# A change to a kernel

A Trainium2 kernel in raw Bass. Each change is traced through the code before it is run; then its result is given, and at the end why.

## The inputs

From the reference program:

~~~python
kernel_name = 'mk_macaron_d4_jaxref_r8_46a4c3'
~~~

The reference program's inputs, by name, type and shape:

~~~text
L0_attn_x: float32 [2, 1024, 128]
L0_attn_log_A: float32 [128]
L0_attn_B_w: float32 [128, 128]
L0_attn_B_b: float32 [128]
L0_attn_C_w: float32 [128, 128]
L0_attn_C_b: float32 [128]
L0_ffn_cn_w1: float32 [128, 128]
L0_ffn_cn_b1: float32 [128]
L0_ffn_cn_w2: float32 [128, 64]
L0_ffn_cn_b2: float32 [64]
L0_ffn_cn_w3: float32 [64, 32]
L0_ffn_cn_b3: float32 [32]
L0_ffn_cn_w4: float32 [32, 1]
L0_ffn_cn_b4: float32 [1]
L0_ffn_gc_w1: float32 [128, 64]
L0_ffn_gc_b1: float32 [64]
L0_ffn_gc_w2: float32 [64, 32]
L0_ffn_gc_b2: float32 [32]
L0_ffn_gc_w3: float32 [32, 1]
L0_ffn_gc_b3: float32 [1]
L0_ffn_adaptive_range: float32 [1]
L1_attn_Wq: float32 [128, 128]
L1_attn_bq: float32 [128]
L1_attn_Wk: float32 [128, 128]
L1_attn_bk: float32 [128]
L1_attn_Wv: float32 [128, 128]
L1_attn_bv: float32 [128]
L1_attn_Wo: float32 [128, 128]
L1_attn_bo: float32 [128]
L1_ffn_router_w: float32 [128, 8]
L1_ffn_up_w: float32 [7, 128, 512]
L1_ffn_gate_w: float32 [7, 128, 512]
L1_ffn_down_w: float32 [7, 512, 128]
L1_ffn_shared_up_w: float32 [128, 512]
L1_ffn_shared_gate_w: float32 [128, 512]
L1_ffn_shared_down_w: float32 [512, 128]
L2_attn_norm_w: float32 [128]
L2_attn_norm_b: float32 [128]
L2_attn_qkv_w: float32 [384, 128]
L2_attn_qkv_b: float32 [384]
L2_attn_proj_w: float32 [128, 128]
L2_attn_proj_b: float32 [128]
L2_ffn_w1_w: float32 [512, 128]
L2_ffn_w1_s: float32 [512]
L2_ffn_w2_w: float32 [512, 128]
L2_ffn_w2_s: float32 [512]
L2_ffn_h1_w: float32 [512, 512]
L2_ffn_h1_s: float32 [512]
L2_ffn_h2_w: float32 [512, 512]
L2_ffn_h2_s: float32 [512]
L2_ffn_w3_w: float32 [128, 512]
L2_ffn_w3_s: float32 [128]
L3_attn_norm1_w: float32 [128]
L3_attn_norm2_w: float32 [128]
L3_attn_g_wq: float32 [128, 128]
L3_attn_g_kv_down: float32 [128, 32]
L3_attn_g_k_up: float32 [32, 32]
L3_attn_g_v_up: float32 [32, 32]
L3_attn_g_wo: float32 [128, 128]
L3_attn_l_wq: float32 [128, 128]
L3_attn_l_wk: float32 [128, 32]
L3_attn_l_wv: float32 [128, 32]
L3_attn_l_wo: float32 [128, 128]
L3_ffn_Wg: float32 [128, 32]
L3_ffn_W1: float32 [32, 128, 64]
L3_ffn_W2: float32 [32, 64, 128]
L3_ffn_W3: float32 [32, 128, 64]
L3_ffn_Ws1: float32 [128, 128]
L3_ffn_Ws2: float32 [128, 128]
L3_ffn_Ws3: float32 [128, 128]
~~~

## The kernel

This version passes the check below. Parts that the changes do not touch are left out, as marked.

~~~python
from contextlib import ExitStack
import numpy as np
import concourse.bass as bass
from concourse import mybir
ALU = mybir.AluOpType
ACT = mybir.ActivationFunctionType
AX = mybir.AxisListType
F32 = mybir.dt.float32
BF16 = mybir.dt.bfloat16
U16 = mybir.dt.uint16
I32 = mybir.dt.int32
P = 128
D = 128
# ... lines 14 to 17 left out
NC = N // CH
TPC = CH // P
# ... lines 20 to 53 left out
    def chain(self, ins):
        self.after(self.did(ins))
class Core:
    def __init__(self, nc, ctx):
        self.nc, self.ctx = nc, ctx
# ... lines 59 to 71 left out
        self.psum = ctx.enter_context(nc.psum_tensor("psum", [P, 8, CH], F32))
    def sb(self, ctx, name, shape, dt=F32):
        return ctx.enter_context(self.nc.sbuf_tensor(name, shape, dt))
# ... lines 75 to 93 left out
class LayerNorm:
    BANKS = (6, 7)
    def __init__(self, core, ctx, tag, banks=BANKS, ahead=0, call=None):
# ... lines 97 to 109 left out
    def join(self, v, c):
        if self.call is None:
            return
        k = self.k
        v.wait_ge(k.routed_in[c], 16 * (self.call + 1))
        tiles = slice(TPC * c, TPC * (c + 1))
        v.tensor_tensor(k.x[:, tiles, :], k.x[:, tiles, :], k.routed[:, tiles, :], ALU.add).then_inc(self.joined, 1)
# ... lines 117 to 126 left out
    def normalise(self, v, c):
        k = self.k
        v.wait_ge(self.var_ready, TPC * (c + 1 - self.ahead))
        v.wait_ge(self.rstd_ready, c + 1 - self.ahead)
        for t in range(TPC * c, TPC * (c + 1)):
            v.tensor_scalar(k.xn[:, t, :], k.x[:, t, :], k.meanvar[:, t, 0:1], k.rstd[:, t:t + 1],
                            ALU.subtract, ALU.mult).then_inc(self.xn_ready, 1)
# ... lines 134 to 147 left out
    def tensor(self, pe, c):
        k = self.k
        if c >= 2:
            pe.wait_ge(self.xnT_ready, c - 1)
        for t in range(TPC):
            if c >= self.ahead:
                pe.wait_ge(self.xn_ready, TPC * (c - self.ahead) + t + 1)
            ins = pe.transpose(k.psum[:, self.banks[c % len(self.banks)], t * P:(t + 1) * P], k.xn[:, TPC * c + t, :], k.c("ident"))
        ins.then_inc(self.turned, 1)
# ... lines 157 to 160 left out
class Ahead:
    def __init__(self, core, ctx, tag, src, dst, behind=None, rms_eps=None, grow=None, eps=LN_EPS):
        self.k, self.src, self.dst, self.behind, self.rms_eps = core, src, dst, behind, rms_eps
        self.grow, self.eps = grow, eps
        if rms_eps:
            self.square = core.sb(ctx, tag + "square", [P, NT])
# ... lines 167 to 182 left out
    def normalise(self, v, c):
        k = self.k
        v.wait_ge(self.var_ready, TPC * (c + 1))
        v.wait_ge(self.rstd_ready, c + 1)
        for t in range(TPC * c, TPC * (c + 1)):
            if self.rms_eps:
                ins = v.tensor_scalar(self.dst[:, t, :], self.src[:, t, :], k.rstd[:, t:t + 1], None, ALU.mult)
            else:
                ins = v.tensor_scalar(self.dst[:, t, :], self.src[:, t, :], k.meanvar[:, t, 0:1], k.rstd[:, t:t + 1], ALU.subtract, ALU.mult)
            ins.then_inc(self.xn_ready, 1)
    def pool(self, g, c):
# ... lines 194 to 197 left out
        if self.rms_eps:
            mean = k.meanvar[:, a:b, 0]
            g.tensor_tensor(self.square[:, a:b], mean, mean, ALU.mult).then_inc(self.square_step, 1)
            g.wait_ge(self.square_step, 2 * c + 1)
            g.tensor_tensor(self.square[:, a:b], self.square[:, a:b], var, ALU.add).then_inc(self.square_step, 1)
# ... lines 203 to 210 left out
class FrontNorm:
    def __init__(self, core, ctx, tag, on_scalar=False, places=PLACES):
# ... lines 213 to 248 left out
    def vector(self, v, p):
# ... lines 250 to 252 left out
        for t in self.tiles(p):
            v.tensor_scalar(k.xn[:, t, :], k.x[:, t, :], k.meanvar[:, t, 0:1], k.rstd[:, t:t + 1],
                            ALU.subtract, ALU.mult).then_inc(self.xn_ready, 1)
    def scalar(self, act, p):
        k = self.k
        act.wait_ge(self.rstd_ready, p + 1)
        for t in self.tiles(p):
            act.activation(k.xn[:, t, :], k.x[:, t, :], ACT.Identity, bias=self.minus[:, t:t + 1],
                           scale=k.rstd[:, t:t + 1]).then_inc(self.xn_ready, 1)
    def turn(self, pe, p, bank):
        k = self.k
        for i, t in enumerate(self.tiles(p)):
            pe.wait_ge(self.xn_ready, TPC * p + i + 1)
            ins = pe.transpose(k.psum[:, bank, i * P:(i + 1) * P], k.xn[:, t, :], k.c("ident"))
        ins.then_inc(self.turned, 1)
# ... lines 268 to 299 left out
def front_stage(core, w0, w0_in, w0_rest, first, later, tag):
    nc = core.nc
    CYCLES = 3
    PAIRS = NC // 2
# ... lines 304 to 312 left out
    with ExitStack() as ctx:
# ... lines 314 to 394 left out
        def _(v):
# ... lines 396 to 399 left out
            def numbers():
                v.wait_ge(core.const_in, 16)
                s.chain(v.tensor_reduce(behind[:, :], core.c("earlier"), AX.X, ALU.add))
                v.tensor_scalar(core.xn_row[:, :, D], core.c("block_start")[:, 0:NT], behind[:, 0:1], float(P), ALU.subtract, ALU.add).then_inc(core.numbered, 1)
                v.tensor_scalar(core.spare[:, :], core.c("block_start"), behind[:, 0:1], float(N + 2 * P - 1), ALU.subtract, ALU.add).then_inc(core.numbered, 1)
# ... lines 405 to 417 left out
            def part_sum(call, p):
                v.wait_ge(norms[2 * call].xnT_ready, p + 1)
                v.tensor_reduce(ctx_sum[:, p:p + 1], out(p), AX.X, ALU.add).then_inc(sum_ready, 1)
# ... lines 421 to 439 left out
            def join(call, p):
                v.wait_ge(back, call * NC + p + 1)
                v.scalar_tensor_tensor(x_of(p), core.psum[:, TAIL_BANK[p], :], 0.5, x_of(p), ALU.mult, ALU.add).then_inc(joined, 1)
# ... lines 443 to 548 left out
        def _(pe):
# ... lines 550 to 561 left out
            def layer3(cyc, q):
                a, _ = L0_COLS["cn_w3"]
                pe.wait_ge(hid2_ready, cyc * PAIRS + q + 1)
# ... lines 565 to 567 left out
            def layer4(cyc, q):
                a, n = L0_COLS["cn_w4"]
                pe.wait_ge(hid3_ready, cyc * PAIRS + q + 1)
# ... lines 571 to 693 left out
        def _(act):
# ... lines 695 to 710 left out
            def gelu3(cyc, q):
                act.wait_ge(l3_out, cyc * PAIRS + q + 1)
                act.activation(hid3[:, q, :], core.psum[0:64, L3_BANK + q, :], ACT.Gelu, bias=w("cn_b3", 64)).then_inc(hid3_ready, 1)
            def tanh4(cyc, q):
                for p in (2 * q, 2 * q + 1):
                    act.wait_ge(l4_out, cyc * NC + p + 1)
                    act.activation(gate[:, p, :], core.psum[:, p, :], ACT.Tanh, bias=half_b[:, 0:1], scale=0.5).then_inc(gate_ready, 1)
# ... lines 718 to 757 left out
            act.activation(decay[:, :], w("log_A"), ACT.Tanh, scale=0.5).then_inc(decay_ready, 1)
# ... lines 759 to 785 left out
def top1_stage(core, ahead, w1, w1_in, dram_experts, shared, shared_in, sorted_x, routed_y, cleared, scattered, returned, call, tag, later=False, last_work=None):
    nc = core.nc
    E, HT = 8, 4
# ... lines 789 to 799 left out
    with ExitStack() as ctx:
        ln = LayerNorm(core, ctx, tag, ahead=ahead)
# ... lines 802 to 964 left out
            def turn(k):
                pe.wait_ge(rows_in[group_of[k]], 16)
                if k:
                    pe.wait_ge(rowsT_ready, k)
                pe.transpose(core.psum[:, TURN, 0:P], rows[:, k, 0:D], core.c("ident")).then_inc(turn_pe, 1)
# ... lines 970 to 1032 left out
        def _(v):
# ... lines 1034 to 1040 left out
            v.tensor_tensor(logit[:, :, :], lp, wide(most[:, :]), ALU.subtract).then_inc(shifted, 1)
# ... lines 1042 to 1125 left out
            def join(c):
                v.wait_ge(core.routed_in[c], 16 * (call + 1))
                tiles = slice(TPC * c, TPC * (c + 1))
                v.tensor_tensor(core.x[:, tiles, :], core.x[:, tiles, :], core.routed[:, tiles, :], ALU.add).then_inc(joined, 1)
# ... lines 1130 to 1141 left out
def mlp_stage(core, w2, w2_in, tag, ahead, norms, call=None):
# ... lines 1143 to 1145 left out
    PAIRS = ((0, 1), (3, 2))
# ... lines 1147 to 1158 left out
    with ExitStack() as ctx:
        ln = LayerNorm(core, ctx, tag, ahead=ahead, call=call)
# ... lines 1161 to 1175 left out
        summed = core.sem(ctx, tag + "summed")
# ... lines 1177 to 1204 left out
        def _(g):
# ... lines 1206 to 1208 left out
            for layer, name in enumerate(("h1T", "h2T")):
# ... lines 1210 to 1212 left out
                g.tensor_tensor(s3, a11, a21, ALU.subtract).then_inc(joint_ready, 1)
                g.wait_ge(joint_ready, 4 * layer + 1)
                g.tensor_tensor(s2, s1, a11, ALU.subtract).then_inc(joint_ready, 1)
                g.wait_ge(joint_ready, 4 * layer + 3)
                g.tensor_tensor(s4, a12, s2, ALU.subtract).then_inc(joint_ready, 1)
# ... lines 1218 to 1221 left out
        def _(act):
            act.wait_ge(w2_in, 16)
            ln.scalar(act, 0)
            for c in range(NC):
                for j in range(HT):
# ... lines 1227 to 1232 left out
                    act.activation(gate[:, n % 2, :], core.psum[:, GATE[n % 2], :], ACT.Silu, scale=w("s1", j)).then_inc(silu_ready, 1)
            def keep(u, p, which, read_by):
                for j in range(HALF):
                    act.wait_ge(product_pe, multiplied(u, p, j))
                    if u and read_by is not None:
                        act.wait_ge(summed, sum_of(u - 1, read_by, j))
                    dst = kept[:, which, j, :] if which < 2 else result(u, HALF + j, 1)
                    act.activation(dst, core.psum[:, BANK_A + j, :], ACT.Copy).then_inc(kept_ready, 1)
            def gelu(u, row, side, which=None):
                scale = ("sh1", "sh2")[u // 2]
                for j in range(HALF):
# ... lines 1244 to 1247 left out
                    else:
                        act.wait_ge(summed, sum_of(u, which, j))
                        src = dst
                    act.activation(dst, src, ACT.Gelu, scale=w(scale, HALF * row + j)).then_inc(gelu_ready, 1)
# ... lines 1252 to 1260 left out
        def _(pe):
# ... lines 1262 to 1293 left out
            for u in range(UNITS):
# ... lines 1295 to 1305 left out
                for j in range(HALF):
                    if u:
                        pe.wait_ge(summed, sum_of(u - 1, C11, j))
# ... lines 1309 to 1320 left out
                for j in range(HALF):
                    if u:
                        pe.wait_ge(summed, sum_of(u - 1, C21, j))
# ... lines 1324 to 1331 left out
                for j in range(HALF):
                    pe.wait_ge(summed, sum_of(u, C22, j))
# ... lines 1334 to 1338 left out
        def _(v):
# ... lines 1340 to 1349 left out
            def part(u, t, k):
                left, right = ((source(u, k, 1), source(u, k, 0)), (source(u, HALF + k, 1), apart[:, T1, k, :]),
                               (source(u, HALF + k, 1), source(u, k, 1)), (source(u, HALF + k, 0), apart[:, T2, k, :]))[t]
                if t in (T2, T4):
                    v.wait_ge(apart_ready, parted(u, T1 if t == T2 else T2, k))
                if u:
                    v.wait_ge(product_pe, multiplied(u - 1, (P5, P6, P7, P4)[t], 1))
                v.tensor_tensor(apart[:, t, k, :], left, right, ALU.subtract).then_inc(apart_ready, 1)
# ... lines 1358 to 1393 left out
            for u in range(UNITS):
                for j in range(HALF):
                    v.wait_ge(kept_ready, copied(u, 0, j))
                    v.wait_ge(product_pe, multiplied(u, P2, j))
                    v.tensor_tensor(result(u, j, 0), core.psum[:, BANK_B + j, :], kept[:, 0, j, :], ALU.add).then_inc(summed, 1)
# ... lines 1399 to 1402 left out
                for j in range(HALF):
                    v.wait_ge(kept_ready, copied(u, 2, j))
                    v.wait_ge(product_pe, multiplied(u, P7, j))
                    v.tensor_tensor(result(u, HALF + j, 1), core.psum[:, BANK_C + j, :], result(u, HALF + j, 1), ALU.add).then_inc(summed, 1)
# ... lines 1407 to 1416 left out
                for j in range(HALF):
                    v.wait_ge(kept_ready, copied(u, 1, j))
                    v.wait_ge(product_pe, multiplied(u, P4, j))
                    v.tensor_tensor(result(u, HALF + j, 0), core.psum[:, BANK_C + j, :], kept[:, 1, j, :], ALU.add).then_inc(summed, 1)
# ... lines 1421 to 1432 left out
class Norm:
    BANKS = (6, 7)
    def __init__(self, core, ctx, tag, src, dst, rms=False, eps=LN_EPS, ahead=0, grow=None):
        self.ahead, self.grow = ahead, grow
        self.k, self.src, self.dst, self.rms, self.eps = core, src, dst, rms, eps
        self.square = core.sb(ctx, tag + "square", [P, NT])
# ... lines 1439 to 1453 left out
    def normalise(self, v, c):
        k = self.k
        v.wait_ge(self.var_ready, TPC * (c + 1 - self.ahead))
        v.wait_ge(self.rstd_ready, c + 1 - self.ahead)
        for t in range(TPC * c, TPC * (c + 1)):
            if self.rms:
                ins = v.tensor_scalar(self.dst[:, t, :], self.src[:, t, :], k.rstd[:, t:t + 1], None, ALU.mult)
            else:
                ins = v.tensor_scalar(self.dst[:, t, :], self.src[:, t, :], k.meanvar[:, t, 0:1], k.rstd[:, t:t + 1],
                                      ALU.subtract, ALU.mult)
            ins.then_inc(self.xn_ready, 1)
# ... lines 1465 to 1470 left out
    def pool(self, g):
        k = self.k
        s = Steps(g, self.pool_step)
        for c in range(self.ahead, NC):
            a, b = TPC * c, TPC * (c + 1)
            g.wait_ge(self.var_ready, b - TPC * self.ahead)
            var, mean, r = k.meanvar[:, a:b, 1], k.meanvar[:, a:b, 0], k.rstd[:, a:b]
# ... lines 1478 to 1486 left out
    def tensor(self, pe, c):
        k = self.k
        if c >= 2:
            pe.wait_ge(self.xnT_ready, c - 1)
        for t in range(TPC):
            if c >= self.ahead:
                pe.wait_ge(self.xn_ready, TPC * (c - self.ahead) + t + 1)
            ins = pe.transpose(k.psum[:, self.BANKS[c % 2], t * P:(t + 1) * P], self.dst[:, TPC * c + t, :], k.c("ident"))
        ins.then_inc(self.turned, 1)
    def scalar(self, act, c, gain=1.0, bias=0.0):
        k = self.k
        act.wait_ge(self.turned, c + 1)
        act.activation(k.xnT[:, c * CH:(c + 1) * CH], k.psum[:, self.BANKS[c % 2], :], ACT.Identity, bias=bias, scale=gain).then_inc(self.xnT_ready, 1)
class Stacks:
    PARTS = 3
    GUARDS = slice(96, 96 + PARTS)
    def __init__(self, core, ctx, tag, sems, scratch, rows, key_shape, ring, ahead, pair=1):
# ... lines 1504 to 1539 left out
    def load(self, sp, n, pieces=range(5)):
# ... lines 1541 to 1544 left out
        for half in [i for i in pieces if i < HALVES]:
            q = self.scratch[0][b, half, g * HD:(g + 1) * HD, :, :].rearrange("d i t -> (d i) t")
            sp.dma_start(self.qs[0:rows, slot, half, :, :].rearrange("r h t -> r (h t)"),
                         q.unsqueeze(1).broadcast_to([parts * HD, parts, GROUP * CH])).then_inc(sem, 16)
# ... lines 1549 to 1555 left out
class LastSplit:
# ... lines 1557 to 1570 left out
    def vector(self, v, p):
        for i, step in enumerate(self.steps):
# ... lines 1573 to 1575 left out
            v.tensor_tensor(self.rest[i], self.stacks.last[i] if p == 1 else self.rest[i], self.parts[i][:, p - 1, step % 2, :],
                            ALU.subtract).then_inc(self.rest_ready[i], 1)
# ... lines 1578 to 1582 left out
class Split:
# ... lines 1584 to 1605 left out
    def vector_part(self, v, step, p, i, source):
# ... lines 1607 to 1611 left out
        v.tensor_tensor(self.rest[i][:, :], source if p == 1 else self.rest[i][:, :], self.parts[i][:, p - 1, step % 2, :],
                        ALU.subtract).then_inc(self.rest_ready[i], 1)
# ... lines 1614 to 1626 left out
class BankSplit:
# ... lines 1628 to 1639 left out
    def part(self, act, step, p, i):
        if p == 0:
            act.wait_ge(self.heads_pe[i], step + 1)
            if step >= 2:
                act.wait_ge(self.spilled[i][step % 2], 16 * (self.PARTS, self.pair)[i] * (step // 2))
        else:
            act.wait_ge(self.rest_pe[i], (self.PARTS - 1) * step + p)
        act.activation(self.parts[i][:, p, step % 2, :], self.banks[i][step % 2], ACT.Copy).then_inc(self.part_ready[i], 1)
    def subtract(self, pe, step, p, i):
        n = self.banks[i][step % 2].shape[0]
        pe.wait_ge(self.part_ready[i], self.PARTS * step + p)
        pe.matmul(self.banks[i][step % 2], self.minus[0:n, 0:n], self.parts[i][:, p - 1, step % 2, :], start=False, stop=True,
                  skip_group_check=True).then_inc(self.rest_pe[i], 1)
# ... lines 1653 to 1664 left out
HEADS, HD = 16, 8
GROUP = 4
# ... lines 1667 to 1685 left out
def rope_project_stage(core, w3, w3_in, rope, v_all, stacks, tag):
# ... lines 1687 to 1694 left out
    with ExitStack() as ctx:
        ln = LayerNorm(core, ctx, tag, banks=(NORM_BANK, V_BANK, NORM_BANK, NORM_BANK))
# ... lines 1697 to 1721 left out
        def _(pe):
# ... lines 1723 to 1739 left out
            pe.wait_ge(rope.wide_ready, 2 * GROUP)
# ... lines 1741 to 1781 left out
            def turn(c, n):
                i, turned = ORDER[n]
                v.wait_ge(qk_pe, 4 * c + n + 1)
                if c:
                    v.wait_ge(sp_.heads_pe[i], c)
                at = c * CH % T
                column = qk_bank(i, turned)
                v.scalar_tensor_tensor((cosed, sined)[turned][:, i, :], core.psum[:, qk_bank(i, turned), :], rope.bias[:, column:column + 1],
                                       rope.table[:, turned, at:at + CH], ALU.add, ALU.mult).then_inc(qk_read, 1)
# ... lines 1791 to 1847 left out
def attend_guarded_stage(core, late_load, masks, masks_in, v_all, stacks, ones, w_out, w_out_in, b_out, out, tag, norms):
# ... lines 1849 to 1855 left out
    PROBS = 4
# ... lines 1857 to 1910 left out
    with ExitStack() as ctx:
# ... lines 1912 to 1981 left out
        def _(g):
# ... lines 1983 to 1991 left out
            def split(n, half, item):
# ... lines 1993 to 1996 left out
                part = left[:, half, :]
                for p in range(PARTS):
                    g.tensor_copy(most_parts[:, half, p, :], part).then_inc(split_step, 1)
                    if p < PARTS - 1:
                        g.wait_ge(split_step, done + 2 * p + 1)
                        g.tensor_tensor(rest[:, p, :], part, most_parts[:, half, p, :], ALU.subtract).then_inc(split_step, 1)
                        g.wait_ge(split_step, done + 2 * p + 2)
                        part = rest[:, p, :]
            def mask_probs(n, b):
                g.wait_ge(probs_ready, n * UNITS + first_unit[b + 1])
                part = probs[:, (n * BLOCKS + b) % PROBS, :, 0:P]
                g.affine_select(part, part, pattern=[[0, G], [1, P]], compare_op=ALU.is_ge, fill=0.0, base=0, channel_multiplier=-1).then_inc(masked, 1)
# ... lines 2009 to 2027 left out
        def _(pe):
# ... lines 2029 to 2035 left out
            def max_unit(i, n, unit):
                qt, lo, hi, h0, heads = unit
# ... lines 2038 to 2060 left out
            def scores(n, u):
                b, h0, heads = units[u]
# ... lines 2063 to 2096 left out
            def turn(n, half):
                pe.wait_ge(o_copied, 2 * n + half + 1)
                for t in range(KPH):
                    ins = pe.transpose(core.psum[:, O_BANK[half], t * P:(t + 1) * P], o[:, half, t * P:(t + 1) * P], core.c("ident"))
                ins.then_inc(o_turned, 1)
# ... lines 2102 to 2105 left out
            def project(c, bank):
                pe.wait_ge(oT_ready, c + 1)
                for t in range(TPC):
                    ins = pe.matmul(core.psum[:, bank, t * P:(t + 1) * P], core.xnT[:, c * CH + t * P:c * CH + (t + 1) * P], w_out, start=True, stop=True)
                ins.then_inc(y_pe, 1)
# ... lines 2111 to 2140 left out
        def _(act):
            def exps(n, u):
                b, h0, heads = units[u]
# ... lines 2144 to 2149 left out
                act.activation(probs[:, (n * BLOCKS + b) % PROBS, h0:h0 + heads, 0:wide], src, ACT.Exp, scale=SCALE).then_inc(probs_ready, 1)
# ... lines 2151 to 2179 left out
        def _(v):
            def max_unit(i, n, unit):
                qt, lo, hi, h0, heads = unit
# ... lines 2183 to 2186 left out
                v.tensor_reduce(most[:, row, h0:h0 + heads, qt % KPH], src, AX.X, ALU.max).then_inc(max_read, 1)
# ... lines 2188 to 2200 left out
            def normalise(n, half):
                v.wait_ge(o_turned, 2 * n + half + 1)
                turned = core.psum[:, O_BANK[half], :].rearrange("p (t h f) -> p t h f", h=G, f=32)
                if n or half:
                    v.wait_ge(o_ready, 2 * n + half)
                v.reciprocal(sums[:, :, :], turned[:, :, :, HD]).then_inc(sums_ready, 1)
                v.wait_ge(sums_ready, 2 * n + half + 1)
                t0, a = n // GPB * KT + half * KPH, n % GPB * (G * HD)
                dst = otok[:, t0:t0 + KPH, a:a + G * HD].rearrange("p t (h d) -> p t h d", d=HD)
                v.tensor_tensor(dst, turned[:, :, :, 0:HD], sums[:, :, :].unsqueeze(3).broadcast_to([P, KPH, G, HD]), ALU.mult).then_inc(o_ready, 1)
# ... lines 2211 to 2243 left out
def attend_causal_stage(core, masks, masks_in, v_all, stacks, w_out, w_out_in, out, tag, norms):
# ... lines 2245 to 2250 left out
    PROBS = 4
# ... lines 2252 to 2271 left out
    with ExitStack() as ctx:
# ... lines 2273 to 2330 left out
        def _(pe):
            pe.wait_ge(w_out_in, 16)
            def scores(n, u):
                b, h0, heads = units[u]
# ... lines 2335 to 2368 left out
            def turn(n, half):
                pe.wait_ge(o_copied, 2 * n + half + 1)
                for t in range(KPH):
                    ins = pe.transpose(core.psum[:, O_BANK[half], t * P:(t + 1) * P], o[:, half, t * P:(t + 1) * P], core.c("ident"))
                ins.then_inc(o_turned, 1)
# ... lines 2374 to 2377 left out
            def project(c, bank):
                pe.wait_ge(oT_ready, c + 1)
                for t in range(TPC):
                    ins = pe.matmul(core.psum[:, bank, t * P:(t + 1) * P], core.xnT[:, c * CH + t * P:c * CH + (t + 1) * P], w_out, start=True, stop=True)
                ins.then_inc(y_pe, 1)
# ... lines 2383 to 2408 left out
        def _(act):
            def exps(n, u):
                b, h0, heads = units[u]
# ... lines 2412 to 2423 left out
                act.activation(probs[:, (n * BLOCKS + b) % PROBS, h0:h0 + heads, 0:wide], src, ACT.Exp, scale=SCALE).then_inc(probs_ready, 1)
# ... lines 2425 to 2439 left out
        def _(v):
# ... lines 2441 to 2445 left out
            def mask_probs(n, b):
                v.wait_ge(probs_ready, n * UNITS + first_unit[b + 1])
                part = probs[:, (n * BLOCKS + b) % PROBS, :, 0:P]
                v.tensor_tensor(part, part, keep[:, :].unsqueeze(1).broadcast_to([P, G, P]), ALU.mult).then_inc(masked, 1)
            def normalise(n, half):
                v.wait_ge(o_turned, 2 * n + half + 1)
                turned = core.psum[:, O_BANK[half], :].rearrange("p (t h f) -> p t h f", h=G, f=32)
                if n or half:
                    v.wait_ge(o_ready, 2 * n + half)
                v.reciprocal(sums[:, :, :], turned[:, :, :, HD]).then_inc(sums_ready, 1)
                v.wait_ge(sums_ready, 2 * n + half + 1)
                t0, a = n // GPB * KT + half * KPH, n % GPB * (G * HD)
                dst = otok[:, t0:t0 + KPH, a:a + G * HD].rearrange("p t (h d) -> p t h d", d=HD)
                v.tensor_tensor(dst, turned[:, :, :, 0:HD], sums[:, :, :].unsqueeze(3).broadcast_to([P, KPH, G, HD]), ALU.mult).then_inc(o_ready, 1)
# ... lines 2460 to 2469 left out
            for n in range(GROUPS):
                for b in range(BLOCKS):
# ... lines 2472 to 2488 left out
                    if (n, b - KPH) in NORM_AHEAD:
                        following.normalise(v, NORM_AHEAD[n, b - KPH])
            copy_o(GROUPS - 1, 1)
            normalise(GROUPS - 1, 1)
            v.wait_ge(y_added, NC - 1)
            following.statistics(v, NC - 2)
            following.normalise(v, NC - 2)
            add(NC - 1, O_BANK[0])
def attend_band_stage(core, masks, masks_in, v_all, stacks, window, w_out, w_out_in, out, also, tag):
# ... lines 2498 to 2500 left out
    G = GROUP
# ... lines 2502 to 2510 left out
    PROBS = 3
# ... lines 2512 to 2515 left out
    with ExitStack() as ctx:
# ... lines 2517 to 2539 left out
        tail = LastSplit(core, ctx, tag + "t_", stacks, [core.sb(ctx, f"{tag}rest{i}", [part.shape[0], CH])[:, :] for i, part in enumerate(stacks.parts)])
# ... lines 2541 to 2568 left out
        def _(pe):
# ... lines 2570 to 2611 left out
            def turn(n, half):
                pe.wait_ge(o_copied, 2 * n + half + 1)
                for t in range(KPH):
                    ins = pe.transpose(core.psum[:, O_BANK + half, t * P:(t + 1) * P], o[:, half, t * P:(t + 1) * P], core.c("ident"))
                ins.then_inc(o_turned, 1)
# ... lines 2617 to 2620 left out
            def project(c, bank):
                pe.wait_ge(oT_ready, c + 1)
                for t in range(TPC):
                    ins = pe.matmul(core.psum[:, bank, t * P:(t + 1) * P], core.xnT[:, c * CH + t * P:c * CH + (t + 1) * P], w_out, start=True, stop=True)
                ins.then_inc(y_pe, 1)
            for step in range(STEPS):
# ... lines 2627 to 2638 left out
                if step - 2 in PROJECT:
# ... lines 2640 to 2644 left out
                    project(c, Y_BANK)
# ... lines 2646 to 2652 left out
            project(NC - 2, Y_BANK)
            pe.wait_ge(o_ready, 2 * GROUPS)
            project_turn(NC - 1, 0)
            project(NC - 1, 1)
        @block.scalar
        def _(act):
# ... lines 2659 to 2667 left out
            for step in range(STEPS):
# ... lines 2669 to 2673 left out
                act.activation(probs[:, step % PROBS, :, :, :].rearrange("p i h q -> p i (h q)"), src, ACT.Exp, scale=SCALE).then_inc(probs_ready, 1)
# ... lines 2675 to 2686 left out
        def _(v):
            def normalise(n, half):
                v.wait_ge(o_turned, 2 * n + half + 1)
                turned = core.psum[:, O_BANK + half, :].rearrange("p (t h f) -> p t h f", h=G, f=32)
                if n or half:
                    v.wait_ge(o_ready, 2 * n + half)
                v.reciprocal(sums[:, :, :], turned[:, :, :, HD]).then_inc(sums_ready, 1)
                v.wait_ge(sums_ready, 2 * n + half + 1)
                t0, a = n // GPB * KT + half * KPH, n % GPB * (G * HD)
                dst = otok[:, t0:t0 + KPH, a:a + G * HD].rearrange("p t (h d) -> p t h d", d=HD)
                v.tensor_tensor(dst, turned[:, :, :, 0:HD], sums[:, :, :].unsqueeze(3).broadcast_to([P, KPH, G, HD]), ALU.mult).then_inc(o_ready, 1)
# ... lines 2698 to 2711 left out
            for step in range(STEPS):
                n, u = divmod(step, UNITS)
                v.wait_ge(probs_ready, step + 1)
                part = probs[:, step % PROBS, :, :, :].rearrange("p i h q -> p (i h) q")
                v.tensor_tensor(part, part, keep[:, :].unsqueeze(1).broadcast_to([P, PER_UNIT * G, REACH]), ALU.mult).then_inc(masked, 1)
# ... lines 2717 to 2719 left out
                if u == 0 and n:
                    normalise(n - 1, 0)
                if u == 2 and n:
                    normalise(n - 1, 1)
                if step - 3 in PROJECT:
                    add(PROJECT[step - 3], Y_BANK)
            normalise(GROUPS - 1, 0)
            normalise(GROUPS - 1, 1)
            add(NC - 2, Y_BANK)
            add(NC - 1, 1)
def channels_stage(core, w4, w4_in, xr, tag, norms):
# ... lines 2731 to 2737 left out
    with ExitStack() as ctx:
        last = LayerNorm(core, ctx, tag + "x_", ahead=NC - 1)
        ln = Norm(core, ctx, tag, core.xn, xr, ahead=NC - 1)
# ... lines 2741 to 2814 left out
        def _(act):
# ... lines 2816 to 2820 left out
            for b in range(NB):
                act.wait_ge(most_ready, b + 1)
                act.activation(prob[:, b, :], core.psum[:, S_BANK[b], 0:D], ACT.Exp, bias=most[:, b:b + 1], scale=SCALE,
# ... lines 2824 to 2828 left out
        def _(v):
# ... lines 2830 to 2832 left out
            for t in range(NT):
                if t == TPC:
                    last.normalise(v, NC - 1)
                    v.wait_ge(last.xn_ready, TPC)
                    ln.statistics(v, NC - 1)
                if t == 2 * TPC:
                    ln.normalise(v, NC - 1)
                v.wait_ge(qk_pe, t + 1)
                v.tensor_tensor(qk[:, t, :, :].rearrange("p i d -> p (i d)"), core.psum[:, t % 2, 0:2 * D], w("qk_b"), ALU.add).then_inc(qk_ready, 1)
            for b in range(NB):
                v.wait_ge(score_pe, b + 1)
                s.chain(v.tensor_reduce(most[:, b:b + 1], core.psum[:, S_BANK[b], 0:D], AX.X, ALU.max))
                v.tensor_scalar(most[:, b:b + 1], most[:, b:b + 1], -SCALE, None, ALU.mult).then_inc(most_ready, 1)
            for b in range(NB):
                v.wait_ge(exps, b + 1)
                s.chain(v.reciprocal(total[:, b:b + 1], total[:, b:b + 1]))
                v.tensor_scalar(prob[:, b, :], prob[:, b, :], total[:, b:b + 1], None, ALU.mult).then_inc(prob_ready, 1)
            for c in range(NC):
# ... lines 2851 to 2854 left out
                for norm in following:
# ... lines 2856 to 2858 left out
                    if c == 1:
                        norm.normalise(v, 0)
def top4_stage(core, ahead, w5, w5_in, dram_experts, dram_factor, tag, norm=None, last_work=None, dram_out=None):
    nc = core.nc
    E, TOP, CAPACITY = 32, 4, 4 * N * 4 // 32
    PAIRS = E // 2
    HALF = P // 2
    STEPS = NC + PAIRS * NC
# ... lines 2867 to 2878 left out
    def pair_of(n):
        return n // NC - 1 if n < BY_CHUNK else PAIRS - 2 + (n - BY_CHUNK) % 2
# ... lines 2881 to 2885 left out
    with ExitStack() as ctx:
        ln = LayerNorm(core, ctx, tag, banks=(0, 1), ahead=ahead)
# ... lines 2888 to 2899 left out
        before = core.sb(ctx, tag + "before", [P, P])
# ... lines 2901 to 2962 left out
        def _(sp):
# ... lines 2964 to 2973 left out
            sp.dma_start(shared[:, :, :], dram_experts[PAIRS]).then_inc(shared_in, 16)
# ... lines 2975 to 2983 left out
            for pair in range(PAIRS):
                if pair + FACTORS < PAIRS:
                    factors(pair + FACTORS)
                if pair + SLOTS < PAIRS:
# ... lines 2988 to 3036 left out
            def turn():
                pe.wait_ge(factor_ready, 1)
                pe.wait_ge(ranks_read, 1)
                for c in range(NC):
                    ins = pe.transpose(core.psum[:, TURNED, c * P:(c + 1) * P], factor[:, TPC * c:TPC * (c + 1), :].rearrange("p t e -> p (t e)"), core.c("ident"))
                ins.then_inc(turn_pe, 1)
# ... lines 3043 to 3106 left out
        def _(v):
            s = Steps(v, dve_step)
            v.tensor_tensor(before[:, :], core.c("earlier"), core.c("ones"), ALU.subtract).then_inc(before_set, 1)
# ... lines 3110 to 3119 left out
            v.tensor_tensor(logit[:, :, :], lp, wide(top[:, :, 0]), ALU.subtract).then_inc(shifted, 1)
# ... lines 3121 to 3123 left out
            s.chain(v.tensor_reduce(places[:, :], above[:, :, :], AX.X, ALU.add))
# ... lines 3125 to 3131 left out
            s.chain(v.tensor_reduce(total[:, :], prob[:, :, :], AX.X, ALU.add))
            s.chain(v.reciprocal(total[:, :], total[:, :]))
# ... lines 3134 to 3174 left out
            for n in range(BY_CHUNK, STEPS):
# ... lines 3176 to 3182 left out
                if c >= 0 and odd and following:
                    following.normalise(v, c)
# ... lines 3185 to 3189 left out
class TurnTable:
    TILES, KV = T // P, 4
    QK = D + KV * HD
    HN = QK // HD
    def __init__(self, core, ctx, tag, w5, kind):
        self.src = w5[:, L3_COLS[kind + "cos"][0]:L3_COLS[kind + "cos"][0] + 2 * self.TILES * HD]
        self.turn_by = core.sb(ctx, tag + "turn_by", [P, 2, self.TILES, HD * GROUP])
        self.table = core.sb(ctx, tag + "table", [P, self.TILES, 2, self.QK])
    def scalar(self, act, wide_made, nth):
        wide, n = self.turn_by, 2 * self.TILES * HD
        by_tile = self.src.unsqueeze(2).broadcast_to([P, n, GROUP])
        act.activation(wide[:, :, :, :].rearrange("p f k (d h) -> p (f k d) h", h=GROUP), by_tile, ACT.Copy).then_inc(wide_made, 1)
        act.wait_ge(wide_made, nth)
        for f in range(2):
            dst = self.table[:, :, f, :].rearrange("p k (g r) -> p k g r", r=HD * GROUP)
            act.activation(dst, wide[:, f, :, :].unsqueeze(2).broadcast_to([P, self.TILES, self.HN // GROUP, HD * GROUP]), ACT.Copy)
def gqa_project_stage(core, w5, w5_in, table, v_all, stacks, xr, kind, tag):
    nc = core.nc
    EPS = RMS_EPS
    KV = 4
    QK = D + KV * HD
# ... lines 3211 to 3215 left out
    with ExitStack() as ctx:
# ... lines 3217 to 3220 left out
            row_made = core.sem(ctx, tag + "row_made")
        else:
            ln = Norm(core, ctx, tag, core.xn, xr, rms=True, eps=RMS_EPS, ahead=NC - 1)
        PAIR = stacks.pair
        TILES = T // P
        HN = QK // HD
        WIDE = 2 * QK + VW
        sp_ = BankSplit(core, ctx, tag, [[core.psum[0:n, bank, :] for bank in banks] for n, banks in ((D, (4, 6)), (PAIR * VW, (5, 7)))], stacks)
# ... lines 3229 to 3235 stand in the diff
        early = core.sb(ctx, tag + "early", [P, 1])
        qkv_pe = core.sem(ctx, tag + "qkv_pe")
        v_ready = core.sem(ctx, tag + "v_ready")
        turned_by = core.sem(ctx, tag + "turned_by")
        dve_step = core.sem(ctx, tag + "dve_step")
        mean_ready = core.sem(ctx, tag + "mean_ready")
        root_ready = core.sem(ctx, tag + "root_ready")
        summed = core.sem(ctx, tag + "summed")
        squared = core.sem(ctx, tag + "squared")
# ... lines 3245 to 3256 left out
        QKV_BANK, Q_BANK, K_BANK = (0, 1, 2, 3), (4, 6), (5, 7)
        DOWN_BANK, UP_BANK = 4, 5
        PAIRS = TPC // 2
        @block.gpsimd
        def _(g):
            sp_.pool(g)
            ln.pool(g)
            if kind == "g":
# ... lines 3265 to 3268 left out
                for t in range(NT):
                    g.tensor_scalar(core.xn[:, t, :], core.x[:, t, :], core.meanvar[:, t, 0:1], rise[:, t:t + 1], ALU.subtract, ALU.mult).then_inc(row_made, 1)
# ... lines 3271 to 3274 left out
        def _(pe):
            pe.wait_ge(w5_in, 16)
            if kind == "g":
                pe.transpose(core.psum[0:LATENT, DOWN_BANK, 0:P], w("g_down"), core.c("ident")).then_inc(down_pe, 1)
                ln.tensor(pe, 0)
                pe.wait_ge(down_ready, 1)
                a = L3_COLS["g_k"][0]
                pe.matmul(core.psum[:, UP_BANK, 0:3 * VW], down_turned[:, :], w5[0:LATENT, a:a + 3 * VW], start=True, stop=True).then_inc(up_pe, 1)
            def project_tile(t):
                pe.wait_ge(ln.xnT_ready, t // TPC + 1)
# ... lines 3285 to 3294 stand in the diff
                    pe.wait_ge(sp_.minus_ready, 1)
                if c == 1:
                    pe.wait_ge(ln.xnT_ready, NC)
                if c >= 2:
                    sp_.read(pe, c - 2, 0)
                for t in range(TPC):
                    ins = pe.matmul(core.psum[:, Q_BANK[c % 2], t * P:(t + 1) * P], heads[:, c, t, 0:D], core.c("ident"),
                                    start=(t == 0), stop=True, skip_group_check=True)
                ins.then_inc(sp_.heads_pe[0], 1)
                step, odd = divmod(c, PAIR)
                rows = slice(odd * VW, (odd + 1) * VW)
                for t in range(TPC):
                    ins = pe.matmul(core.psum[rows, K_BANK[step % 2], t * P:(t + 1) * P], heads[:, c, t, D:QK], core.c("ident"),
                                    start=(t == 0), stop=True, tile_position=(0, odd * VW), skip_group_check=True)
                if odd == PAIR - 1:
                    ins.then_inc(sp_.heads_pe[1], 1)
            def subtract(c, p):
                sp_.subtract(pe, c, p, 0)
                step, odd = divmod(c, PAIR)
                if odd == PAIR - 1:
                    sp_.subtract(pe, step, p, 1)
            if kind == "l":
                ln.tensor(pe, 0)
            ln.tensor(pe, 1)
            if kind == "g":
                pe.wait_ge(joined_ready, 4)
# ... lines 3321 to 3340 stand in the diff
            gain = w("norm1" if kind == "g" else "norm2")
            def values(k):
                t = 2 * k
                act.wait_ge(turned_by, k + 1)
                bank = QKV_BANK[t % TPC]
                act.activation(v_all[:, t:t + 2, :], core.psum[:, bank:bank + 2, 2 * QK:WIDE], ACT.Copy).then_inc(v_ready, 1)
            def part(c, p):
                sp_.part(act, c, p, 0)
# ... lines 3349 to 3365 stand in the diff
                act.activation(down_turned[:, :], core.psum[0:LATENT, DOWN_BANK, 0:P], ACT.Copy).then_inc(down_ready, 1)
                act.activation(joined[:, 0:D], w("g_q"), ACT.Copy).then_inc(joined_ready, 1)
                ln.scalar(act, 0, gain=gain)
                act.activation(joined[:, QK:QK + D], w("g_qr"), ACT.Copy).then_inc(joined_ready, 1)
                act.wait_ge(up_pe, 1)
                act.activation(joined[:, D:QK], core.psum[:, UP_BANK, 0:VW], ACT.Copy).then_inc(joined_ready, 1)
                act.activation(joined[:, QK + D:WIDE], core.psum[:, UP_BANK, VW:3 * VW], ACT.Copy).then_inc(joined_ready, 1)
# ... lines 3373 to 3401 stand in the diff
            s = Steps(v, dve_step)
            for c in range(ln.ahead, NC):
                ln.statistics(v, c)
            for c in range(ln.ahead, NC - 1):
                ln.normalise(v, c)
            def products(c, k):
                t = TPC * c + 2 * k
                v.wait_ge(qkv_pe, t + 2)
                if c:
                    v.wait_ge(summed, c)
                bank = QKV_BANK[2 * k]
                at = t % TILES
                v.tensor_tensor(both[:, 2 * k:2 * k + 2, :, :].rearrange("p t f q -> p t (f q)"), core.psum[:, bank:bank + 2, 0:2 * QK],
                                table[:, at:at + 2, :, :].rearrange("p t f q -> p t (f q)"), ALU.mult).then_inc(turned_by, 1)
            def per_head(a):
                return a.rearrange("p t (g h) -> p (t g) h", h=GROUP)
            def both_products(c):
                for k in range(PAIRS):
                    products(c, k)
            def join(c):
# ... lines 3422 to 3433 stand in the diff
                h4 = heads[:, c, :, :].rearrange("p t (g d h) -> p (t g) d h", d=HD, h=GROUP)
# ... lines 3435 to 3455 stand in the diff
        core.sem(ctx, "last")
        block = core.block(ctx)
        @block.sync
        def _(sp):
            for _, _, sem in loads:
                sp.wait_ge(sem, 16)
def build(nc, dram, dram_out):
    with ExitStack() as ctx:
        core = Core(nc, ctx)
# ... lines 3465 to 3478 left out
        scratch = [nc.dram_tensor("scratch_q", (NB, HALVES, GPB * HD, Split.PARTS, GROUP * CH), BF16, kind="Internal").ap(),
# ... lines 3480 to 3482 left out
        def part(tile, cols):
            def of(name, rows=P):
                a, n = cols[name]
                return tile[0:rows, a:a + n]
            return of
        w3_, w5_ = part(w3, L1_COLS), part(w5, L3_COLS)
# ... lines 3489 to 3492 left out
        core.routed_in = [core.weight_sem(ctx, f"routed_in{c}") for c in range(NC)]
        core.x_in = [core.weight_sem(ctx, f"x_in{c}") for c in range(NC)]
        core.ident_in = core.weight_sem(ctx, "ident_in")
        core.const_in = core.weight_sem(ctx, "const_in")
        w0_rest = core.weight_sem(ctx, "w0_rest")
        shared_in = core.weight_sem(ctx, "shared_in")
        core.doubled = core.weight_sem(ctx, "doubled")
        core.zero_set = core.weight_sem(ctx, "zero_set")
        core.mhalf_set = core.weight_sem(ctx, "mhalf_set")
        core.numbered = core.weight_sem(ctx, "numbered")
        def only(tag):
            return lambda ctx: [Ahead(core, ctx, tag, core.x, core.xn)]
        with ExitStack() as mctx:
# ... lines 3506 to 3510 left out
            with ExitStack() as actx:
                v_all = core.sb(actx, "a1_v_all", [P, NT, D])
                stacks = Stacks(core, actx, "a1_", sems["a1_"], scratch, (P, P), [GROUP, T], 3, 1)
# ... lines 3514 to 3558 left out
def laid_out(i):
# ... lines 3560 to 3562 left out
    for dst, src, sign in ((0, 2, 1), (1, 3, -1), (2, 0, -1), (3, 1, 1)):
# ... lines 3564 to 3580 left out
        both = np.concatenate([w, shared[None]])
# ... lines 3582 to 3599 left out
    def grouped(w):
        return w.reshape(w.shape[0], -1, GROUP, HD).swapaxes(2, 3).reshape(w.shape)
# ... lines 3602 to 3652 left out
~~~

## The check

Each version is built for the chip and then run in the instruction-level simulator with its race detector on. The run must end, and the outputs must be finite and agree with the reference within bounds. A version can fail by a data race, a semaphore race, a deadlock, NaN or inf, wrong values, a read of memory that it has not written, or a refusal by the build. The simulator fills memory that was never written with NaN and refuses most reads of bytes that still belong to an earlier tile.

## Change 1, to the kernel above

~~~diff
--- before.py
+++ after.py
@@ -3229,7 +3229,7 @@
         stacks.last = [sp_.banks[0][(NC - 1) % 2], sp_.banks[1][(NC // PAIR - 1) % 2]]
         both = core.sb(ctx, tag + "both", [P, TPC, 2, QK])
         heads = core.sb(ctx, tag + "heads", [P, NC, TPC, QK])
-        square = core.sb(ctx, tag + "squares", [P, TPC, HN, HD])
+        square = core.sb(ctx, tag + "squares", [P, TPC, QK])
         mean = core.sb(ctx, tag + "mean", [P, TPC, HN])
         root = core.sb(ctx, tag + "root", [P, TPC, HN])
         slope = core.sb(ctx, tag + "slope", [P, TPC, HN])
@@ -3285,10 +3285,14 @@
                 if t >= TPC:
                     pe.wait_ge(turned_by, (t - TPC) // 2 + 1)
                     pe.wait_ge(v_ready, (t - TPC) // 2 + 1)
+                    pe.wait_ge(squared, (t - TPC) // 2 + 1)
                 pe.matmul(core.psum[:, QKV_BANK[t % TPC], 0:WIDE], core.xnT[:, t * P:(t + 1) * P], weights, start=True, stop=True).then_inc(qkv_pe, 1)
+            def project_pair(c, k):
+                for t in range(TPC * c + 2 * k, TPC * c + 2 * k + 2):
+                    project_tile(t)
             def project(c):
-                for t in range(TPC * c, TPC * (c + 1)):
-                    project_tile(t)
+                for k in range(PAIRS):
+                    project_pair(c, k)
             def turn(c):
                 pe.wait_ge(heads_ready, c + 1)
                 if c == 0:
@@ -3321,20 +3325,17 @@
             project(0)
             ln.tensor(pe, 2)
             project(1)
-            ln.tensor(pe, 3)
-            project(2)
-            project_tile(3 * TPC)
-            turn(0)
-            project_tile(3 * TPC + 1)
-            subtract(0, 1)
-            project_tile(3 * TPC + 2)
-            subtract(0, 2)
-            project_tile(3 * TPC + 3)
-            turn(1)
-            for c in range(1, NC - 1):
-                subtract(c, 1)
-                subtract(c, 2)
-                turn(c + 1)
+            for c in range(1, NC):
+                if c + 1 < NC:
+                    project_pair(c + 1, 0)
+                turn(c - 1)
+                if c == 1:
+                    ln.tensor(pe, 3)
+                if c + 1 < NC:
+                    project_pair(c + 1, 1)
+                subtract(c - 1, 1)
+                subtract(c - 1, 2)
+            turn(NC - 1)
         @block.scalar
         def _(act):
             act.wait_ge(w5_in, 16)
@@ -3349,17 +3350,18 @@
                 step, odd = divmod(c, PAIR)
                 if odd == PAIR - 1:
                     sp_.part(act, step, p, 1)
-            def squares(c):
-                act.wait_ge(summed, c + 1)
+            def squares(c, k):
+                act.wait_ge(turned_by, PAIRS * c + k + 1)
                 if c:
                     act.wait_ge(mean_ready, c)
-                dst = square[:, :, :, :].rearrange("p t (g h) d -> p (t g) d h", h=GROUP)
-                act.activation(dst, heads[:, c, :, :].rearrange("p t (g d h) -> p (t g) d h", d=HD, h=GROUP), ACT.Square).then_inc(squared, 1)
+                bank = QKV_BANK[2 * k]
+                act.activation(square[:, 2 * k:2 * k + 2, :], core.psum[:, bank:bank + 2, 0:QK], ACT.Square).then_inc(squared, 1)
             def roots(c):
                 act.wait_ge(mean_ready, c + 1)
                 act.activation(root[:, :, :], mean[:, :, :], ACT.Abs_reciprocal_sqrt).then_inc(root_ready, 1)
-            def all_values(c):
+            def squares_and_values(c):
                 for k in range(PAIRS):
+                    squares(c, k)
                     values(PAIRS * c + k)
             if kind == "g":
                 act.wait_ge(down_pe, 1)
@@ -3373,29 +3375,19 @@
             if kind == "l":
                 ln.scalar(act, 0, gain=gain)
             ln.scalar(act, 1, gain=gain)
+            squares_and_values(0)
             ln.scalar(act, 2, gain=gain)
-            all_values(0)
-            squares(0)
-            all_values(1)
+            roots(0)
+            squares_and_values(1)
+            part(0, 0)
             ln.scalar(act, 3, gain=gain)
-            roots(0)
-            squares(1)
-            all_values(2)
-            roots(1)
-            part(0, 0)
-            squares(2)
-            roots(2)
-            part(0, 1)
-            part(0, 2)
-            part(1, 0)
-            part(1, 1)
-            part(1, 2)
-            all_values(3)
-            squares(3)
-            part(2, 0)
-            roots(3)
-            part(2, 1)
-            part(2, 2)
+            for c in range(1, NC):
+                roots(c)
+                part(c - 1, 1)
+                part(c - 1, 2)
+                if c + 1 < NC:
+                    squares_and_values(c + 1)
+                    part(c, 0)
             act.activation(early[:, :], core.zero[:, 0:1], ACT.Exp)
         @block.vector
         def _(v):
@@ -3422,12 +3414,12 @@
                 v.wait_ge(turned_by, PAIRS * (c + 1))
                 v.tensor_tensor(heads[:, c, :, :], both[:, :, 0, :], both[:, :, 1, :], ALU.add).then_inc(summed, 1)
             def means(c):
-                v.wait_ge(squared, c + 1)
-                s.chain(v.tensor_reduce(mean[:, :, :], square[:, :, :, :], AX.X, ALU.add))
+                v.wait_ge(squared, PAIRS * (c + 1))
+                by_head = square[:, :, :].rearrange("p t (g d h) -> p (t g) h d", d=HD, h=GROUP)
+                s.chain(v.tensor_reduce(mean[:, :, :].rearrange("p t (g h) -> p (t g) h", h=GROUP), by_head, AX.X, ALU.add))
                 v.tensor_scalar(mean[:, :, :], mean[:, :, :], 1.0 / HD, EPS, ALU.mult, ALU.add).then_inc(mean_ready, 1)
             def scale(c):
                 v.wait_ge(root_ready, c + 1)
-                s.chain(v.reciprocal(root[:, :, :], root[:, :, :]))
                 s.chain(v.scalar_tensor_tensor(slope[:, :, :], root[:, :, :], -0.5, root[:, :, :], ALU.mult, ALU.mult))
                 s.chain(v.tensor_tensor(slope[:, :, :], slope[:, :, :], mean[:, :, :], ALU.mult))
                 s.chain(v.scalar_tensor_tensor(root[:, :, :], slope[:, :, :], 1.5, root[:, :, :], ALU.add, ALU.mult))
@@ -3435,21 +3427,15 @@
                 v.tensor_tensor(h4, h4, per_head(root[:, :, :]).unsqueeze(2).broadcast_to([P, TPC * HN // GROUP, HD, GROUP]), ALU.mult).then_inc(heads_ready, 1)
             both_products(0)
             join(0)
+            means(0)
             ln.normalise(v, NC - 1)
-            both_products(1)
-            means(0)
-            join(1)
-            both_products(2)
-            scale(0)
-            means(1)
-            join(2)
-            scale(1)
-            means(2)
-            scale(2)
-            both_products(3)
-            join(3)
-            means(3)
-            scale(3)
+            for c in range(1, NC):
+                products(c, 0)
+                scale(c - 1)
+                products(c, 1)
+                join(c)
+                means(c)
+            scale(NC - 1)
 def last_stage(core, loads):
     nc = core.nc
     with ExitStack() as ctx:
~~~

### Trace

1. Hunks in order.
   - `square` becomes `[P, TPC, QK]`, the same byte count as `HN*HD = QK`.
   - `project_tile` gains a wait on `squared`, and `project_pair` is added.
   - The PE schedule of project, `ln.tensor(3)`, turn and subtract is reordered.
   - `squares(c, k)` reads PSUM columns 0:QK per pair instead of `heads`.
   - The ACT order is rewritten.
   - `means` waits on `squared` at 2(c+1) and reduces a permuted view.
   - `scale` loses its `reciprocal`.
   - The DVE order is rewritten.

2. Shapes. QK = 128+32 = 160, HN = 20, GROUP = 4, so g = 5. The activation squares `[P,2,160]` from two banks into `[P,2,160]`. `by_head` is "p (t g) h d": t steps 160 and g steps 32 with count 5, so (t g) merges to 20 entries; h has step 1 and d has step 4. The reduce output "p (t g) h" is [P,20,4], with t step 20 and g step 4, which also merges. `per_head(root)` later uses the same (t g) h order. The operands agree. ScalarE may read PSUM, and `values` already takes two banks in one access.

3. Are squares of the unturned projection the right numbers? `both` is PSUM columns 0:QK times table f=0, plus columns QK:2QK times f=1. `join` sums them in the same column layout. A rotation keeps each head's sum of squares. The table holds the "cos" block and the one after it; their construction is left out. A gain folded into the table would also have entered the old squares, so a plain rotation fits the passing kernel.

4. `reciprocal` removed. `roots` writes `ACT.Abs_reciprocal_sqrt` of `mean`, so by its name root ≈ m^-0.5. `slope` = -0.5·y²·m, then root = (slope+1.5)·y: the Newton step for m^-0.5, which needs y ≈ m^-0.5. The new form feeds it exactly that. The old form fed 1/y = sqrt(m), which gives sqrt(m)(1.5-0.5m²). That equals m^-0.5 only near m = 1, to first order. The old version passes nevertheless, so either the check is tolerant here or the function behaves otherwise than named. The Trainium skill does not say how this function evaluates. By the names and the algebra the new form is the correct one; a residual doubt remains.

5. QKV banks 0..3. PE tile 4 overwrites bank 0 and waits `turned_by` 1, `v_ready` 1, `squared` 1. Tile 6 waits 2 of each; tile 12 waits (12-4)//2+1 = 5; tile 15 waits 6. ACT's `squares(c,k)` waits `turned_by` 2c+k+1, after the DVE read of the same pair. DVE's other product uses the other two banks. PSUM collisions by bank are excluded.

6. `square` reuse. `squares(1,0)` waits `mean_ready` 1, which follows the chained reduce of chunk 0. `means(0)` waits `squared` 2, `means(3)` waits 8. Both pairs are present.

7. `mean` and `root` reuse. `means(1)` comes after `scale(0)`, which waited `root_ready` 1, so ACT has read `mean`. `scale(0)`'s own read of `mean` is chained. `roots(1)` waits `mean_ready` 2, signalled by DVE work queued after the last read of `root`, with the chained reduce completed between. VectorE is strict FIFO and a held wait stands between, so the overwrite is ordered.

8. `heads`: `scale(0)` updates what `join(0)` wrote; `products(1,0)` waited `summed` 1. For chunk 3 the chained reduce in `means(3)` sits between. The ACT reader of `heads` is gone, so its dropped wait has nothing left to protect.

9. Norm banks. For "l", `ln.tensor(3)` writes bank 7 after waiting `xnT_ready` 2, so bank 7 was drained by scalar(1). `turn(0)` uses banks 4 and 5. `turn(1)` takes 6 and possibly 7, and waits `xnT_ready` 4. Can `turn(0)` disturb `ln.tensor(2)` in bank 6? No, the banks differ. The "g" norm constructor is left out.

10. Deadlock, first trips. project(0) gives `qkv_pe` 4; DVE products and join give `turned_by` 2 and `summed` 1; ACT gives `squared` 2 and `v_ready` 2; means(0) gives `mean_ready` 1. PE `ln.tensor(2)` needs `xnT_ready` 1, ACT scalar(2) and roots(0) follow. PE tiles 4..7 run; DVE products(1,0), scale(0) with `root_ready` 1, products(1,1). ACT chunk 1 reaches `squared` 4. PE tiles 8 and 9 need 3. turn(0) needs `heads_ready` 1. ACT part(0,0) needs `heads_pe` 1. `ln.tensor(3)` needs normalise(3), queued before products(1,0). ACT scalar(3) follows.

11. Middle trip, c=2. ACT roots(1), part(0,1) with `rest_pe` 1 from subtract(0,1), part(0,2) with 2. PE tiles 10 and 11 needed counts of 4, present. ACT chunk 2 needs `turned_by` 5 from tiles 8, 9, and 6 after scale(1), whose `root_ready` 2 precedes. PE tiles 12, 13 need `squared` 5, issued on ACT before part(1,0). turn(1) needs `heads_ready` 2. Tiles 14, 15 need 6. subtract(1,1) needs `part_ready` 4 from part(1,0). part(1,1) needs `rest_pe` 3. No cycle.

12. Last trip. ACT chunk 3 needs `turned_by` 7 and 8; scale(2) needs `root_ready` 3 from roots(2), earlier on ACT. turn(2) needs `heads_ready` 3; part(2,0) waits `heads_pe` 3 and the spill of step 0, whose parts are complete. roots(3), part(2,1) and part(2,2) follow, while subtract(2,1) and (2,2) serve them. turn(3) needs `heads_ready` 4 from scale(3). `sp_.read` is left out; its natural condition, parts of steps 0 and 1 copied, holds. All ends.

13. Weighing. No race or cycle appears. The riskiest new access is ACT's read of QKV banks, closed by `pe.wait_ge(squared, (t - TPC) // 2 + 1)`. The only open point is value: the removed `reciprocal`, which the algebra supports removing. The forecast is a pass.

Verdict before the run: it passes the check (chance of passing: 80 in 100).

### Result

The version passed the check.

## Why change 1 passed

A near version failed with a data race:

~~~text
PsumBankConflict: PSUM bank conflict (core 0): Activation READ(psum) and the earlier DVE READ(psum) both use PSUM bank 0, partitions 0-31, and nothing orders them: the earlier instruction is DVE instruction #1640 and engine Activation is only synchronized with DVE instructions through #1619.
Prior Instruction I-18704 : DVE TensorTensor wait:S[gp_qkv_pe]>=2 out=[dt.float32@gp_both_set:[[1280, 128], [1, 640]]] in=[dt.float32@psum_set:[[4096, 128], [512, 2], [1, 320]], dt.float32@gp_table_set:[[2560, 128], [1, 640]]] op=AluOpType.mult  update:S[gp_turned_by]++1
[cut]
~~~

From that version to this one (the hunks that bear on the fault; 3 others are left out):

~~~diff
--- before.py
+++ after.py
@@ -3346,6 +3352,5 @@
                     sp_.part(act, step, p, 1)
             def squares(c, k):
-                t = TPC * c + 2 * k
-                act.wait_ge(qkv_pe, t + 2)
+                act.wait_ge(turned_by, PAIRS * c + k + 1)
                 if c:
                     act.wait_ge(mean_ready, c)
~~~

The place most exposed is ACT's new read of the projection banks. `squares(c, k)` and DVE's `products(c, k)` both read `core.psum[:, bank:bank + 2, ...]` with `bank = QKV_BANK[2 * k]`. A PSUM page of the Trainium skill says two engines on one bank and quadrant at once collide, reads against reads included, and the message applies that rule.

In the near version `squares` waited `qkv_pe` t + 2, the same count DVE's product waits for, so nothing ordered the two reads. The message shows it: a DVE TensorTensor with `wait:S[gp_qkv_pe]>=2`, writing `gp_both_set`, is `products(0, 0)`. The unordered Activation read of bank 0 is likely `squares(0, 0)`.

Here `act.wait_ge(turned_by, PAIRS * c + k + 1)` waits for the increment that this product itself carries, 1 for pair (0, 0). `values` already waited the same way.

The other side is PE's overwrite. Tile 4 into bank 0 waits `turned_by`, `v_ready` and `squared`, each at 1, so both ACT reads and the DVE read are done. DVE's next read of bank 0 waits `qkv_pe` 6, which lies behind those waits. `square` is rewritten only after `mean_ready` c, which the chained reduce precedes.

On a chip. No chip run of this version is shown, and a pass in the simulator leaves that open.

The trace in hindsight. The forecast was right. Step 5 decided it: ACT waits `turned_by` 2c+k+1, and tiles 4, 6, 12 and 15 need 1, 2, 5 and 6, which recount correctly. Step 13 quotes only PE's `squared` wait as the closing line; the near failure concerns the `turned_by` wait, which step 5 had covered. Step 3 rested on the unprinted rotation table, step 9 on the "g" norm constructor, and step 12 guessed the condition in `sp_.read`. Step 4's doubt is settled only for this check: with and without `reciprocal` the kernel passes, so the check does not tell the two forms apart. How the activation evaluates stays open.

To carry over. When a second engine starts reading a PSUM bank and quadrant that another engine also reads, check that the two reads are ordered, for instance by a wait on the first reader's completion, not merely by the matmul both wait for, and that the next matmul into the bank is ordered after both.
